# A change to a kernel

A Trainium2 kernel in Tile for eight cores. Each change is traced through the code before it is run; then its result is given, and at the end why.

## The inputs

From the reference program:

~~~python
kernel_name = 'mk_recurrent_d2_jaxref_r8_94a98e'
~~~

The reference program's inputs, by name, type and shape, before any split over the cores:

~~~text
L0_attn_x: bfloat16 [8, 512, 128]
L0_attn_Wq: bfloat16 [128, 128]
L0_attn_Wk: bfloat16 [128, 128]
L0_attn_Wv: bfloat16 [128, 128]
L0_attn_Wo: bfloat16 [128, 128]
L0_ffn_gate_w: bfloat16 [8, 128]
L0_ffn_expert_w: bfloat16 [8, 128, 128]
L1_attn_Wq: bfloat16 [128, 128]
L1_attn_bq: bfloat16 [128]
L1_attn_Wk: bfloat16 [128, 128]
L1_attn_bk: bfloat16 [128]
L1_attn_Wv: bfloat16 [128, 128]
L1_attn_bv: bfloat16 [128]
L1_attn_Wo: bfloat16 [128, 128]
L1_attn_bo: bfloat16 [128]
L1_attn_slopes: bfloat16 [16]
L1_ffn_Wg: bfloat16 [128, 8]
L1_ffn_W1: bfloat16 [8, 128, 256]
L1_ffn_W2: bfloat16 [8, 256, 128]
~~~

## The kernel

This version passes the check below. Parts that the changes do not touch are left out, as marked.

~~~python
import numpy as np
import concourse.bass as bass
from concourse import mybir
from concourse.kernels.custom_comms.mesh import tile_mesh_allgather_device
F = mybir.ActivationFunctionType
A = mybir.AluOpType
X = mybir.AxisListType.X
f32 = mybir.dt.float32
f16 = mybir.dt.float16
bf16 = mybir.dt.bfloat16
T = 4
SC = float(1.0 / np.sqrt(8.0))
# ... lines 13 to 15 left out
def _consts():
# ... lines 17 to 28 left out
    ident = np.eye(128, dtype=np.float32)
    i32 = np.tile(np.eye(32, dtype=np.float32), (4, 1))
    MK = np.zeros((32, 4, 128), np.float32)
    MT = np.zeros((32, 4, 128), np.float32)
    n = np.arange(128)
    for c in range(4):
        for p in range(32):
            MT[p, c] = np.where(n > 32 * c + p, NEG, 0)
            MK[p, c] = np.where(32 * c + p > n, NEG, 0)
    a16 = ident.astype(np.float16)
    b16 = np.concatenate([m.reshape(128, 512) for m in (KH, KL, QH, QL)], 1).astype(np.float16)
    c16 = np.concatenate([i32, np.tile(MK.reshape(32, 512), (4, 1)), np.tile(MT.reshape(32, 512), (4, 1))], 1).astype(np.float16)
# ... lines 41 to 49 left out
    pref = np.tile(np.arange(8, 0, -1, dtype=np.float32), (128, 4))
# ... lines 51 to 57 left out
def kernel(tc, ins, outs):
# ... lines 59 to 62 left out
    from collections import deque
    from contextlib import ExitStack
    with ExitStack() as es:
        cp = es.enter_context(tc.sbuf_pool(name="const", bufs=1))
        wk = es.enter_context(tc.sbuf_pool(name="work", bufs=3))
        pp = es.enter_context(tc.sbuf_pool(name="probs", bufs=12))
        psS = es.enter_context(tc.psum_pool(name="psS", bufs=3))
        psT = es.enter_context(tc.psum_pool(name="psT", bufs=2))
        psH = es.enter_context(tc.psum_pool(name="psH", bufs=3))
        dr = es.enter_context(tc.tile_pool(name="dr", bufs=1, space=bass.MemoryType.DRAM))
        def mm(out, lhsT, rhs, start, stop, **kw):
# ... lines 74 to 79 stand in the diff
        xv = ins["L0_attn_x"][0].rearrange("(t p) d -> p t d", p=128)
        sp.dma_start(out=x[:, 0, :], in_=xv[:, 0, :])
        ct = [cp.tile(list(m.shape), f32 if k >= 3 else f16, name=f"cst{k}") for k, m in enumerate(cs)]
        a16, b16, c16, a32, b32, c32 = ct
        wraw = [cp.tile([128, 4, 128], bf16, name=f"wraw{L}") for L in range(2)]
        act.dma_start(out=a16[:], in_=dc[0][:])
        sp.dma_start(out=wraw[0][:, 0, :], in_=ins["L0_attn_Wq"][:, :])
# ... lines 87 to 101 left out
        ident16 = a16[:, 0:128]
        KH, KL, QH, QL = [b16[:, 512 * k:512 * k + 512].rearrange("p (g n) -> p g n", g=4) for k in range(4)]
        i32 = c16[:, 0:32]
        MT = c16[:, 544:1056].rearrange("p (c n) -> p c n", c=4)
        MK = c16[:, 32:544].rearrange("p (c n) -> p c n", c=4)
# ... lines 107 to 125 left out
        for b in range(4):
            sp.dma_start(out=bx[32 * b + 24:32 * b + 26, 2, :], in_=sv[b].unsqueeze(0).to_broadcast([2, 4]))
        wg = cp.tile([128, 8], bf16, name="wg")
        sp.dma_start(out=wg[:], in_=ins["L1_ffn_Wg"][:, :])
# ... lines 130 to 133 left out
        act.preload_act_table(F.Exp)
        identb = cp.tile([128, 128], bf16, name="identb")
        mhalf = cp.tile([128, 1], f32, name="mhalf")
        dve.memset(mhalf[:], -0.5)
        st8 = {}
        for L in range(2):
            st8[L] = dict(
                hi=cp.tile([128, T, 128], f16, name=f"xnhi{L}"),
                lo=cp.tile([128, T, 128], f16, name=f"xnlo{L}"),
                Qa=cp.tile([128, 4, 512], f16, name=f"Qa{L}"),
                Ka=cp.tile([128, 4, 512], f16, name=f"Ka{L}"),
                VA=cp.tile([128, T, 16, 32], f16, name=f"VA{L}"),
                g2=cp.tile([128, T, 128], f32, name=f"g2{L}"),
                CB=cp.tile([128, 32, 128], f16, name=f"CB{L}"),
                XM=cp.tile([128, 8, T, 128], f16, name=f"XM{L}"),
                cd=dr.tile([32, 128], f16, name=f"cd{L}"),
            )
        s0, s1 = st8[0], st8[1]
        x1 = cp.tile([128, T, 128], f32, name="x1")
        x2 = cp.tile([128, T, 128], bf16, name="x2")
        HC = cp.tile([128, 16, 512], f16, name="HC")
# ... lines 155 to 157 left out
        QB = cp.tile([128, 4], f32, name="QB")
        KC = cp.tile([128, 4, 512], f32, name="KC")
        cbias = cp.tile([128, 128], f32, name="cbias")
        NM = 4
        Mt = [cp.tile([128, 4, 32], f16, name=f"Mt{k}") for k in range(NM)]
        for k in range(NM):
# ... lines 164 to 170 stand in the diff
            w = cp.tile([128, 3, 128], bf16, name=f"wT{L}")
            act.copy(w[:], ps[:, 0:384].rearrange("p (k n) -> p k n", k=3))
            if L == 0:
                v = ps[:, 0:256].rearrange("p (k n two) -> p k n two", k=2, two=2)
                o = wsw[:].rearrange("p k (n two) -> p k n two", two=2)
                dve.tensor_copy(o[:, :, :, 0], v[:, :, :, 1])
# ... lines 177 to 182 stand in the diff
                for k in range(2):
                    pool.tensor_copy(wx[:, k, :, 0:8], w[:, k, :].rearrange("p (h r) -> p h r", r=8))
                yield
                sl32 = cp.tile([128, 4], f32, name="sl32")
                pool.tensor_scalar(out=sl32[:], in0=bx[:, 2, :], scalar1=float(np.sqrt(8.0)), scalar2=None, op0=A.mult)
                slh = cp.tile([128, 4], f16, name="slh")
                pool.tensor_copy(slh[:], sl32[:])
                pool.tensor_tensor(out=sl32[:], in0=sl32[:], in1=slh[:], op=A.subtract)
                pool.tensor_scalar(out=sl32[:], in0=sl32[:], scalar1=onesc[:, 3:4], scalar2=None, op0=A.mult)
                sh = cp.tile([128, 4], f32, name="sh")
                pool.tensor_scalar(out=sh[:], in0=slh[:], scalar1=onesc[:, 2:3], scalar2=None, op0=A.mult)
                pool.tensor_tensor(out=QB[:], in0=sh[:], in1=sl32[:], op=A.add)
                pool.tensor_tensor(out=QB[:], in0=QB[:], in1=bx[:, 0, :], op=A.add)
                kb = cp.tile([128, 4], f32, name="kb")
# ... lines 197 to 203 stand in the diff
                pool.memset(hal[:], 0.5)
                yield
                mm(ps[:, :128], bvB[:], woT[1][:], True, False)
# ... lines 207 to 212 stand in the diff
            st = wk.tile([128, 6], f32, name="st")
            dve.bn_stats(out=st[:], in_=xin)
            mv = wk.tile([128, 2], f32, name="mv")
            dve.bn_aggr(out=mv[:], in_=st[:])
            ve = wk.tile([128, 1], f32, name="ve")
            dve.tensor_scalar(out=ve[:], in0=mv[:, 1:2], scalar1=1e-5, scalar2=None, op0=A.add)
            rs = wk.tile([128, 1], f32, name="rs")
            pool.tensor_tensor(out=rs[:], in0=ve[:], in1=mhalf[:], op=A.pow)
            yield
# ... lines 222 to 236 stand in the diff
            yield
            vp = ps[:, :128].rearrange("p (h r) -> p h r", r=8)
# ... lines 239 to 248 stand in the diff
                mm(o, w, s["lo"][:, t, :], False, True)
            yield
            eng = dve if fast else pool
            hi = wk.tile([128, 2, 128], f16, name="qkhi")
            lo = wk.tile([128, 2, 128], f16, name="qklo")
            ta = wk.tile([128, 2, 128], f32, name="ta")
            tb = wk.tile([128, 2, 128], f32, name="tb")
            cb = cosT[:, sl].unsqueeze(1).to_broadcast([128, 2, 128])
# ... lines 257 to 262 stand in the diff
            eng.tensor_tensor(out=lo[:], in0=ta[:], in1=hi[:], op=A.subtract)
# ... lines 264 to 270 stand in the diff
                        mm(o, H[:, g, :], hi[:, k, :], True, False)
                        mm(o, Lo[:, g, :], lo[:, k, :], False, True)
                    yield
                    pv = ps.rearrange("p (g n) -> p g n", g=2)
                    gs = slice(half * 2, half * 2 + 2)
                    if k == 0:
                        act.copy(s["Qa"][:, gs, sl], pv)
# ... lines 278 to 283 stand in the diff
            s = s1
# ... lines 285 to 291 stand in the diff
                        w = wx[:, k, 4 * g:4 * g + 4, :].rearrange("p b r -> p (b r)")
                        mm(o, w, s["hi"][:, t, :], True, False)
                        mm(o, w, s["lo"][:, t, :], False, True)
                    yield
                    gs = slice(half * 2, half * 2 + 2)
                    pv = ps.rearrange("p (g n) -> p g n", g=2)
                    if k == 1:
                        dve.tensor_tensor(out=s["Ka"][:, gs, sl], in0=pv, in1=KC[:, gs, sl], op=A.add)
                    else:
# ... lines 301 to 354 stand in the diff
            ov = ot[:, 0:72].rearrange("p (g c) -> p g c", c=36)
            rD = wk.tile([128, 2, 4], f32, name="rD")
            dve.reciprocal(rD[:], ov[:, :, 32:36])
            dve.tensor_tensor(
# ... lines 359 to 373 stand in the diff
            g2 = st8[L]["g2"][:, t, :]
            if L == 1:
                dve.tensor_tensor(out=s[:], in0=ps[:, :128], in1=cbias[:], op=A.add)
                dve.tensor_tensor(out=s[:], in0=s[:], in1=g2, op=A.mult)
                dve.tensor_tensor(out=x2[:, t, :], in0=s[:], in1=x1[:, t, :], op=A.add)
# ... lines 379 to 384 stand in the diff
            mx = wk.tile([128, T], f32, name="mx")
            dve.tensor_reduce(out=mx[:, :n], in_=gs, axis=X, op=A.max)
            eq = wk.tile([128, T, 8], f32, name="eq")
            dve.tensor_tensor(out=eq[:, :n], in0=gs, in1=bc(mx[:, :n]), op=A.is_equal)
            dve.tensor_tensor(out=eq[:, :n], in0=eq[:, :n], in1=pref[:, :n], op=A.mult)
            m2 = wk.tile([128, T], f32, name="m2")
            dve.tensor_reduce(out=m2[:, :n], in_=eq[:, :n], axis=X, op=A.max)
            oh = wk.tile([128, T, 8], f32, name="oh")
            dve.tensor_tensor(out=oh[:, :n], in0=eq[:, :n], in1=bc(m2[:, :n]), op=A.is_equal)
# ... lines 394 to 404 stand in the diff
            yield
            cbv = s["CB"][:].rearrange("p (t e) n -> p t e n", e=8)
            for e in range(8):
                pool.tensor_tensor(out=s["XM"][:, e, t0:t0 + n], in0=s["hi"][:, t0:t0 + n], in1=cbv[:, t0:t0 + n, e, :], op=A.mult)
# ... lines 409 to 415 stand in the diff
                mm(o, s["lo"][:, t, :], w, False, True)
            return ps[:, 0:8 * n].rearrange("p (t e) -> p t e", e=8)
        def silu2(L, t, y):
            s = st8[L]
            th = wk.tile([128, 128], f32, name="th")
# ... lines 421 to 449 stand in the diff
            for e in range(8):
                mm(y, s0["XM"][:, e, t, :], ewT[:, e, :], False, e == 7)
                if e == 3:
                    yield
# ... lines 454 to 465 stand in the diff
            gs2 = gs2[:, :n]
            dve.scalar_tensor_tensor(out=gs2, in0=oh1[:, :n], scalar=-1e30, in1=gs, op0=A.mult, op1=A.add)
            m2, oh2 = top1(gs2, n)
            dd = wk.tile([128, T], f32, name="dd")
            dve.tensor_tensor(out=dd[:, :n], in0=m2[:, :n], in1=m1[:, :n], op=A.subtract)
            yield
            ee = wk.tile([128, T], f32, name="ee")
            act.activation(ee[:, :n], dd[:, :n], F.Exp)
            yield
            w1 = wk.tile([128, T], f32, name="w1")
            dve.tensor_scalar(out=w1[:, :n], in0=ee[:, :n], scalar1=1.0, scalar2=None, op0=A.add)
            dve.reciprocal(w1[:, :n], w1[:, :n])
            w2 = wk.tile([128, T], f32, name="w2")
            dve.tensor_tensor(out=w2[:, :n], in0=ee[:, :n], in1=w1[:, :n], op=A.mult)
            cc = wk.tile([128, T, 8], f32, name="cc")
            dve.tensor_tensor(out=oh1[:, :n], in0=oh1[:, :n], in1=bc(w1[:, :n]), op=A.mult)
            dve.tensor_tensor(out=oh2[:, :n], in0=oh2[:, :n], in1=bc(w2[:, :n]), op=A.mult)
            dve.tensor_tensor(out=cc[:, :n], in0=oh1[:, :n], in1=oh2[:, :n], op=A.add)
            yield
# ... lines 485 to 496 stand in the diff
                if k % 4 == 3:
                    yield
            yield from silu2(1, t, y)
        def send(t0, n):
            ev = cp.tile([128, 8, n * 128], bf16, name=f"every{t0}")
            tile_mesh_allgather_device(tc, ev[:], x2[:, t0:t0 + n, :].rearrange("p t d -> p (t d)"), "R p f -> S p R f", replica_groups=[list(range(8))])
# ... lines 503 to 604 stand in the diff
~~~

## The check

Each version is built for the chip and then run in the instruction-level simulator with its race detector on. The run must end, and the outputs must be finite and agree with the reference within bounds. A version can fail by a data race, a semaphore race, a deadlock, NaN or inf, wrong values, a read of memory that it has not written, or a refusal by the build. The simulator fills memory that was never written with NaN and refuses most reads of bytes that still belong to an earlier tile. Tile gives a tile its slot at its first write; tiles of one tag take their slots in the order in which the code first writes them, while other ready work may be reordered; a deadlock over slots is found when the kernel is built.

## Change 1, to the kernel above

~~~diff
--- before.py
+++ after.py
@@ -74,6 +74,14 @@
             return pe.matmul(out, lhsT, rhs, start=start, stop=stop, skip_group_check=True, **kw)
         def mbank(dtype=f32):
             return psH.tile([128, 512 if dtype == f32 else 1024], dtype, tag="h", name="h")
+        credit = [3]
+        def gbank(dtype=f32, n=256):
+            while credit[0] == 0:
+                yield
+            credit[0] -= 1
+            return mbank(dtype)[:, 0:(1024 if dtype == bf16 else n)]
+        def free():
+            credit[0] += 1
         def hbank():
             return psH.tile([128, 512], f32, tag="h", name="h")[:, 0:256]
         x = cp.tile([128, T, 128], bf16, name="x")
@@ -164,7 +172,7 @@
             dve.memset(Mt[k][:], 0.0)
         mi = [0]
         def weights(L):
-            ps = mbank(bf16)
+            ps = yield from gbank(bf16)
             for k in range(4):
                 pe.transpose(ps[:, k * 128:(k + 1) * 128], wraw[L][:, k, :], identb[:])
             yield
@@ -177,6 +185,7 @@
                 dve.tensor_copy(o[:, :, :, 1], v[:, :, :, 0])
             wo = cp.tile([128, 128], f32, name=f"woT{L}")
             act.mul(wo[:], ps[:, 384:512], 0.5)
+            free()
             wT[L], woT[L] = w, wo
             yield
             if L == 1:
@@ -197,7 +206,7 @@
                 pool.tensor_tensor(out=kb[:].rearrange("p (a c) -> p a c", c=2), in0=bx[:, 1, :].rearrange("p (a c) -> p a c", c=2), in1=onesc[:, 0:2].unsqueeze(1).to_broadcast([128, 2, 2]), op=A.add)
                 for g in range(4):
                     pool.tensor_scalar(out=KC[:, g, :], in0=pos, scalar1=kb[:, g:g + 1], scalar2=None, op0=A.add)
-                ps = hbank()
+                ps = yield from gbank()
                 bvB = cp.tile([128, 128], f32, name="bvB")
                 pool.tensor_copy(bvB[:], bvc[:].to_broadcast([128, 128]))
                 hal = cp.tile([128, 128], bf16, name="hal")
@@ -207,6 +216,7 @@
                 mm(ps[:, :128], hal[:], bor[:], False, True)
                 yield
                 dve.tensor_copy(cbias[:], ps[:, :128])
+                free()
         def ln_T(L, t):
             xin = (x if L == 0 else x1)[:, t, :]
             s = st8[L]
@@ -222,15 +232,16 @@
             xn = wk.tile([128, 128], f32, name="xn")
             dve.tensor_scalar(out=xn[:], in0=xin, scalar1=mv[:, 0:1], scalar2=rs[:], op0=A.subtract, op1=A.mult)
             yield
-            ps = hbank()
+            ps = yield from gbank()
             pe.transpose(ps[:, :128], xn[:], ident32)
             yield
             act.copy(s["hi"][:, t, :], ps[:, :128])
             dve.tensor_tensor(out=s["lo"][:, t, :], in0=ps[:, :128], in1=s["hi"][:, t, :], op=A.subtract)
+            free()
             yield
         def v_part(L, t):
             s = st8[L]
-            ps = hbank()
+            ps = yield from gbank()
             mm(ps[:, :128], s["hi"][:, t, :], wT[L][:, 2, :], True, L == 1)
             if L == 0:
                 mm(ps[:, :128], s["lo"][:, t, :], wT[L][:, 2, :], False, True)
@@ -239,10 +250,11 @@
             act.copy(s["VA"][:, t, :, 0:8], vp)
             if L == 0:
                 dve.tensor_tensor(out=s["VA"][:, t, :, 8:16], in0=vp, in1=s["VA"][:, t, :, 0:8], op=A.subtract)
+            free()
         def qkv0(t, fast):
             s = s0
             sl = slice(t * 128, t * 128 + 128)
-            ps = mbank()
+            ps = yield from gbank(n=512)
             for k, w in ((1, wT[0][:, 1, :]), (3, wsw[:, 1, :]), (0, wT[0][:, 0, :]), (2, wsw[:, 0, :])):
                 o = ps[:, k * 128:(k + 1) * 128]
                 mm(o, w, s["hi"][:, t, :], True, False)
@@ -257,6 +269,7 @@
             sb = sinT[:, sl].unsqueeze(1).to_broadcast([128, 2, 128])
             dve.tensor_tensor(out=ta[:], in0=ps[:, 0:256].rearrange("p (k n) -> p k n", k=2), in1=cb, op=A.mult)
             dve.tensor_tensor(out=tb[:], in0=ps[:, 256:512].rearrange("p (k n) -> p k n", k=2), in1=sb, op=A.mult)
+            free()
             eng.tensor_tensor(out=ta[:], in0=ta[:], in1=tb[:], op=A.add)
             yield
             act.copy(hi[:], ta[:])
@@ -264,7 +277,7 @@
             yield
             for k, H, Lo in ((1, KH, KL), (0, QH, QL)):
                 for half in range(2):
-                    ps = hbank()
+                    ps = yield from gbank()
                     for i in range(2):
                         g = half * 2 + i
                         o = ps[:, i * 128:(i + 1) * 128]
@@ -278,6 +291,7 @@
                     else:
                         for i in range(2):
                             act.activation(s["Ka"][:, half * 2 + i, sl], pv[:, i, :], F.Identity, bias=onesc[:, i:i + 1])
+                    free()
             yield
             yield from v_part(0, t)
         def qkv1(t):
@@ -285,7 +299,7 @@
             sl = slice(t * 128, t * 128 + 128)
             for k in (1, 0):
                 for half in range(2):
-                    ps = hbank()
+                    ps = yield from gbank()
                     for i in range(2):
                         g = half * 2 + i
                         o = ps[:, i * 128:(i + 1) * 128]
@@ -301,54 +315,83 @@
                         for i in range(2):
                             g = half * 2 + i
                             act.activation(s["Qa"][:, g, sl], pv[:, i, :], F.Identity, bias=QB[:, g:g + 1])
+                    free()
             yield
             yield from v_part(1, t)
-        def s_head(L, t, half, gl, b, M):
-            Qa, Ka = st8[L]["Qa"], st8[L]["Ka"]
-            sl = slice(t * 128, t * 128 + 128)
-            W = (t + 1) * 128 if L == 0 else 512
+        units = [(L, t, half) for L in range(2) for t in range(T) for half in range(2)]
+        NH = 8 * len(units)
+        LEAD = 10
+        Ms, Q2s, Os, Ps, Ons = {}, {}, {}, {}, {}
+        def slot(n, i):
+            st_ops, st_masks, s_ops, s_masks = [], [], [], []
+            if n is not None:
+                L, t, half = units[n // 8]
+                gl, b = n % 8 // 4, n % 4
+                Ka, Q2 = st8[L]["Ka"], Q2s[n // 8]
+                g = half * 2 + gl
+                nj = t + 1 if L == 0 else T
+                W = nj * 128
+                rg = slice(32 * b, 32 * b + 32)
+                ST = psT.tile([128, 512], f32, tag="T", name="ST")
+                for j in range(nj):
+                    st_ops.append((ST[:, j * 128:(j + 1) * 128], Ka[rg, g, j * 128:(j + 1) * 128], Q2[rg, gl, :], True, not (L == 0 and j == t), b))
+                if L == 0:
+                    for c in range(4):
+                        st_masks.append((ST[:, t * 128 + 32 * c:t * 128 + 32 * c + 32], MT[rg, c, :], i32[rg, :], False, c == 3, b))
+            if i is not None:
+                iL, it, ihalf = units[i // 8]
+                igl, ib = i % 8 // 4, i % 4
+                if i % 8 == 0:
+                    Ms[i // 8] = Mt[i // 8 % NM]
+                M = Ms[i // 8]
+                iW = (it + 1) * 128 if iL == 0 else 512
+                ig = ihalf * 2 + igl
+                irg = slice(32 * ib, 32 * ib + 32)
+                S = psS.tile([128, 512], f32, tag="S", name="S")
+                s_ops.append((S[:, :iW], st8[iL]["Qa"][irg, ig, it * 128:it * 128 + 128], st8[iL]["Ka"][irg, ig, 0:iW], True, iL == 1, ib))
+                if iL == 0:
+                    for c in range(4):
+                        s_masks.append((S[:, it * 128 + 32 * c:it * 128 + 32 * c + 32], MK[irg, c, :], i32[irg, :], False, c == 3, ib))
+            seq = st_ops[:1] + s_ops + st_ops[1:]
+            for k in range(4):
+                seq += st_masks[k:k + 1] + s_masks[k:k + 1]
+            for o, l, r, sta, sto, bb in seq:
+                mm(o, l, r, sta, sto, tile_position=(32 * bb, 0))
+            if i is not None:
+                dve.tensor_reduce(out=M[:, ib, 26 + igl:27 + igl], in_=S[:, :iW], axis=X, op=A.max, negate=True)
+            if n is not None:
+                P = pp.tile([128, 512], f16, name="P")
+                act.activation(P[:, :W], ST[:, :W], F.Exp, scale=SC)
+                Ps[n] = P
+        def q2_gen(u):
+            L, t, half = units[u]
+            ps = yield from gbank()
+            mm(ps[:, :128], Ms[u][:].rearrange("p a b -> p (a b)"), ident16, True, True)
+            yield
+            Q2 = wk.tile([128, 2, 128], f16, name="Q2")
+            dve.tensor_tensor(out=Q2[:], in0=ps[:, :128].unsqueeze(1).to_broadcast([128, 2, 128]), in1=st8[L]["Qa"][:, half * 2:half * 2 + 2, t * 128:t * 128 + 128], op=A.add)
+            Q2s[u] = Q2
+            free()
+        def pv_group(n):
+            u = n // 8
+            L, t, half = units[u]
+            gl = n % 8 // 4
             g = half * 2 + gl
-            rg = slice(32 * b, 32 * b + 32)
-            S = psS.tile([128, 512], f32, tag="S", name="S")
-            mm(S[:, :W], Qa[rg, g, sl], Ka[rg, g, 0:W], True, L == 1, tile_position=(32 * b, 0))
-            if L == 0:
-                for c in range(4):
-                    mm(S[:, t * 128 + 32 * c:t * 128 + 32 * c + 32], MK[rg, c, :], i32[rg, :], False, c == 3, tile_position=(32 * b, 0))
-            dve.tensor_reduce(out=M[:, b, 26 + gl:27 + gl], in_=S[:, :W], axis=X, op=A.max, negate=True)
-        def q2_make(L, t, half, M):
-            sl = slice(t * 128, t * 128 + 128)
-            ps = hbank()
-            mm(ps[:, :128], M[:].rearrange("p a b -> p (a b)"), ident16, True, True)
-            Q2 = wk.tile([128, 2, 128], f16, name="Q2", bufs=3)
-            dve.tensor_tensor(out=Q2[:], in0=ps[:, :128].unsqueeze(1).to_broadcast([128, 2, 128]), in1=st8[L]["Qa"][:, half * 2:half * 2 + 2, sl], op=A.add)
-            return Q2
-        def st_head(L, t, g, gl, b, Q2, between):
-            Ka = st8[L]["Ka"]
-            nj = t + 1 if L == 0 else T
-            W = nj * 128
-            rg = slice(32 * b, 32 * b + 32)
-            ST = psT.tile([128, 512], f32, tag="T", name="ST")
-            for j in range(nj):
-                mm(ST[:, j * 128:(j + 1) * 128], Ka[rg, g, j * 128:(j + 1) * 128], Q2[rg, gl, :], True, not (L == 0 and j == t), tile_position=(32 * b, 0))
-                if j == 0:
-                    between()
-            if L == 0:
-                for c in range(4):
-                    mm(ST[:, t * 128 + 32 * c:t * 128 + 32 * c + 32], MT[rg, c, :], i32[rg, :], False, c == 3, tile_position=(32 * b, 0))
-            P = pp.tile([128, 512], f16, name="P")
-            act.activation(P[:, :W], ST[:, :W], F.Exp, scale=SC)
-            return P
-        def pv_group(L, t, g, Ps, O):
             nj = t + 1 if L == 0 else T
             VA = st8[L]["VA"]
+            if gl == 0:
+                credit[0] -= 1
+                Os[u] = hbank()
+            O = Os[u][:, gl * 128:(gl + 1) * 128]
             for j in range(nj):
                 for b in range(4):
-                    mm(O[32 * b:32 * b + 32, :], VA[:, j, g * 4 + b, :], Ps[b][:, j * 128:(j + 1) * 128], j == 0, j == nj - 1, tile_position=(0, 32 * b))
+                    mm(O[32 * b:32 * b + 32, :], VA[:, j, g * 4 + b, :], Ps[n - 3 + b][:, j * 128:(j + 1) * 128], j == 0, j == nj - 1, tile_position=(0, 32 * b))
         def norm(O, half, On):
             Osb = wk.tile([128, 2, 128], f32, name="Osb")
             act.copy(Osb[:], O.rearrange("p (g n) -> p g n", g=2))
-            yield
-            ot = hbank()
+            free()
+            yield
+            ot = yield from gbank()
             for gl in range(2):
                 mm(ot[:, gl * 36:gl * 36 + 36], Osb[:, gl, :], sel2, True, True)
             yield
@@ -359,15 +402,17 @@
                 out=On[:, half * 64:half * 64 + 64].rearrange("p (g i r) -> p g i r", g=2, r=8),
                 in0=ov[:, :, 0:32].rearrange("p g (i r) -> p g i r", r=8),
                 in1=rD[:].unsqueeze(3).to_broadcast([128, 2, 4, 8]), op=A.mult)
+            free()
             yield
         def post(L, t, On):
-            ps = hbank()
+            ps = yield from gbank()
             pe.transpose(ps[:, :128], On[:], ident32)
             yield
             OT = wk.tile([128, 128], f32, name="OT")
             act.copy(OT[:], ps[:, :128])
-            yield
-            ps = hbank()
+            free()
+            yield
+            ps = yield from gbank()
             mm(ps[:, :128], OT[:], woT[L][:], True, True)
             yield
             s = wk.tile([128, 128], f32, name="s")
@@ -379,6 +424,7 @@
             else:
                 dve.tensor_tensor(out=s[:], in0=ps[:, :128], in1=g2, op=A.mult)
                 dve.tensor_tensor(out=x1[:, t, :], in0=s[:], in1=x[:, t, :], op=A.add)
+            free()
             yield
         def top1(gs, n):
             bc = lambda ap: ap.unsqueeze(2).to_broadcast([128, n, 8])
@@ -394,11 +440,12 @@
             return mx, oh
         def spread(L, oh, t0, n):
             s = st8[L]
-            ps = hbank()
+            ps = yield from gbank()
             pe.transpose(ps[:8 * n, :128], oh[:, :n].rearrange("p t e -> p (t e)"), ident32)
             yield
             cT = wk.tile([32, 128], f16, name="cT")
             dve.tensor_copy(cT[:8 * n, :], ps[:8 * n, :128])
+            free()
             r = slice(8 * t0, 8 * t0 + 8 * n)
             sp.dma_start(out=s["cd"][r], in_=cT[:8 * n, :])
             sp.dma_start(out=s["CB"][:, r], in_=s["cd"][r].unsqueeze(0).to_broadcast([128, 8 * n, 128]))
@@ -409,7 +456,7 @@
                 yield
         def gate(L, w, t0, n):
             s = st8[L]
-            ps = hbank()
+            ps = yield from gbank()
             for t in range(t0, t0 + n):
                 o = ps[:, (t - t0) * 8:(t - t0) * 8 + 8]
                 mm(o, s["hi"][:, t, :], w, True, False)
@@ -421,29 +468,33 @@
             act.activation(th[:], y, F.Tanh, scale=0.5)
             yield
             dve.scalar_tensor_tensor(out=s["g2"][:, t, :], in0=th[:], scalar=1.0, in1=y, op0=A.add, op1=A.mult)
+            free()
             yield
         ewT = cp.tile([128, 8, 128], bf16, name="ewT")
         gwT = cp.tile([128, 8], bf16, name="gwT")
         def ffn0():
-            ps = mbank(bf16)
+            ps = yield from gbank(bf16)
             pe.transpose(ps[:, 0:8], gw[:, :], identb[0:8, 0:8])
             yield
             dve.tensor_copy(gwT[:], ps[:, 0:8])
-            yield
-            gs = gate(0, gwT[:], 0, T)
+            free()
+            yield
+            gs = yield from gate(0, gwT[:], 0, T)
             yield
             mx, oh = top1(gs, T)
+            free()
             yield
             yield from spread(0, oh, 0, T)
             for q in range(2):
-                ps = mbank(bf16)
+                ps = yield from gbank(bf16)
                 for e in range(4):
                     pe.transpose(ps[:, e * 128:(e + 1) * 128], ewraw[:, q * 4 + e, :], identb[:])
                 yield
                 act.copy(ewT[:, q * 4:q * 4 + 4, :], ps[:, 0:512].rearrange("p (e n) -> p e n", e=4))
+                free()
                 yield
         def ffn0_y(t):
-            ps = hbank()
+            ps = yield from gbank()
             y = ps[:, :128]
             mm(y, s0["hi"][:, t, :], ident16, True, False)
             mm(y, s0["lo"][:, t, :], ident16, False, False)
@@ -454,12 +505,13 @@
             yield
             yield from silu2(0, t, y)
         def ffn1(t0, n):
-            gp = gate(1, wg[:], t0, n)
+            gp = yield from gate(1, wg[:], t0, n)
             yield
             bc = lambda ap: ap.unsqueeze(2).to_broadcast([128, n, 8])
             gs = wk.tile([128, T, 8], f32, name="gs")
             gs = gs[:, :n]
             dve.tensor_copy(gs, gp)
+            free()
             m1, oh1 = top1(gs, n)
             yield
             gs2 = wk.tile([128, T, 8], f32, name="gs2")
@@ -485,12 +537,13 @@
             yield from spread(1, cc, t0, n)
             for k in range(16):
                 e, c = k // 2, k % 2
-                ps = mbank()
+                ps = yield from gbank(n=512)
                 mm(ps[:, 0:128 * n], W1[:, e, c * 128:(c + 1) * 128], s1["XM"][:, e, t0:t0 + n].rearrange("p t n -> p (t n)"), True, True)
                 yield
                 act.activation(HC[:, k, t0 * 128:(t0 + n) * 128], ps[:, 0:128 * n], F.Relu)
+                free()
         def ffn1_y(t):
-            ps = hbank()
+            ps = yield from gbank()
             y = ps[:, :128]
             for k in range(16):
                 mm(y, HC[:, k, t * 128:(t + 1) * 128], W2[:, k // 2, k % 2, :], k == 0, k == 15)
@@ -503,102 +556,115 @@
             for t in range(n):
                 sp.dma_start(out=outs[0].rearrange("r (t p) d -> p t r d", p=128)[:, t0 + t], in_=ev[:, :, t * 128:(t + 1) * 128])
             yield
-        q = deque()
-        def add(key, *gens):
-            for gen in gens:
-                q.append((key, gen))
-        def tick(n=1):
-            for _ in range(n):
-                while q:
+        lanes = [deque() for _ in range(4)]
+        done = set()
+        def add(lane, key, gen, *waits):
+            def g():
+                for w in waits:
+                    while w not in done:
+                        yield
+                yield from gen
+                done.add(key)
+            lanes[lane].append(g())
+        def tick(which=(0, 1, 2, 3)):
+            for k in which:
+                lane = lanes[k]
+                while lane:
                     try:
-                        next(q[0][1])
+                        next(lane[0])
                         break
                     except StopIteration:
-                        q.popleft()
+                        lane.popleft()
         def need(key):
-            while any(k == key for k, _ in q):
+            for _ in range(1000):
+                if key in done:
+                    return
                 tick()
+            raise RuntimeError(key)
         def run(*gens):
             for gen in gens:
                 for _ in gen:
                     pass
-        def step(cur, nxt, rate=1):
-            if nxt is not None:
-                M = Mt[mi[0] % NM]
-                mi[0] += 1
-            for k in range(8):
-                gl, b = k // 4, k % 4
-                def between():
-                    if nxt is not None:
-                        s_head(*nxt, gl, (b + 2) % 4, M)
-                if cur is None:
-                    between()
-                else:
-                    (L, t, half), Q2, On = cur
-                    g = half * 2 + gl
-                    if k == 0:
-                        O = hbank()
-                    if b == 0:
-                        Ps = []
-                    Ps.append(st_head(L, t, g, gl, b, Q2, between))
-                    if b == 3:
-                        pv_group(L, t, g, Ps, O[:, gl * 128:(gl + 1) * 128])
-                tick(rate)
-            Q2 = q2_make(*nxt, M) if nxt is not None else None
-            if cur is not None:
-                q.appendleft((None, norm(O, half, On)))
-            return Q2
         E = mybir.EngineType
         es.enter_context(tc.manual_schedule(engines={E.PE, E.Activation, E.DVE}))
-        dve.tensor_copy(identb[:], ident16)
-        run(ln_T(0, 0), weights(0))
         for L in range(2):
             pool.memset(st8[L]["VA"][:].rearrange("p t h r -> p (t h r)").bitcast(f32), 0.0)
             pool.memset(st8[L]["VA"][:, :, :, 16:17], 1.0)
         pool.memset(wx[:].rearrange("p k h r -> p (k h r)").bitcast(f32), 0.0)
+        dve.tensor_copy(identb[:], ident16)
+        run(ln_T(0, 0), weights(0))
         run(qkv0(0, True))
+        done.add("q00")
         for t in range(1, 4):
-            add("ln0", ln_T(0, t))
-            if t == 1:
-                add("qkv01", qkv0(1, False))
-        add("ffn0", weights(1), ffn0())
-        Q2 = step(None, (0, 0, 0), 2)
-        for t in range(T):
-            On = wk.tile([128, 128], f32, name="On")
-            Q2 = step(((0, t, 0), Q2, On), (0, t, 1), 2)
-            if t < 3:
-                need(f"qkv0{t + 1}")
-                if t < 2:
-                    q.insert(1, (f"qkv0{t + 2}", qkv0(t + 2, False)))
-            Q2 = step(((0, t, 1), Q2, On), (0, t + 1, 0) if t < 3 else None, 2)
-            add(f"l0{t}", ffn0_y(t), post(0, t, On), ln_T(1, t), qkv1(t))
-            if t == 2:
-                add("ffn1", ffn1(0, 3))
-                add("ffn1y", *[ffn1_y(k) for k in range(3)])
-        rest = [e for e in q if e[0] in ("ffn1", "ffn1y")]
-        q2 = [e for e in q if e[0] not in ("ffn1", "ffn1y")]
-        q.clear()
-        q.extend(q2)
-        while q:
+            add(1, f"n0{t}", ln_T(0, t))
+            add(1, f"q0{t}", qkv0(t, False))
+        add(2, "w1", weights(1))
+        add(2, "f0", ffn0(), "n03")
+        for t in range(4):
+            add(2, f"y0{t}", ffn0_y(t))
+        add(2, "f1a", ffn1(0, 3), "n12")
+        for t in range(3):
+            add(2, f"y1{t}", ffn1_y(t))
+        add(2, "f1b", ffn1(3, 1), "n13")
+        add(2, "y13", ffn1_y(3))
+        def finish_unit(u):
+            L, t, half = units[u]
+            if half == 0:
+                Ons[L, t] = wk.tile([128, 128], f32, name="On")
+            add(0, f"o{u}", norm(Os[u], half, Ons[L, t]))
+            if half == 1:
+                add(1, f"p{L}{t}", post(L, t, Ons[L, t]), f"o{u}", f"y{L}{t}")
+                if L == 0:
+                    add(1, f"n1{t}", ln_T(1, t))
+                    add(1, f"q1{t}", qkv1(t), "w1")
+                elif t == 2:
+                    add(3, "send", send(0, 3), "p12")
+        si = [0]
+        def s_next(limit):
+            i = si[0]
+            if i >= limit or i >= NH:
+                return None
+            L, t, half = units[i // 8]
+            if L == 0:
+                need(f"q0{t}")
+            elif "q13" not in done:
+                return None
+            si[0] += 1
+            return i
+        q2n = [0]
+        def q2_try():
+            while q2n[0] < len(units) and si[0] >= 8 * q2n[0] + 8:
+                add(0, f"Q{q2n[0]}", q2_gen(q2n[0]))
+                q2n[0] += 1
+        pend = deque()
+        def flush(n):
+            while pend and pend[0] <= n - 2:
+                if pend[0] % 8 == 3:
+                    while credit[0] == 0:
+                        if n < NH:
+                            return
+                        tick()
+                m = pend.popleft()
+                pv_group(m)
+                if m % 8 == 7:
+                    finish_unit(m // 8)
+        for n in range(NH):
+            if n == 64:
+                flush(NH)
+                need("q13")
+            while si[0] < n + LEAD and (n == 0 or n == 64):
+                slot(None, s_next(n + LEAD))
+                tick()
+                q2_try()
+            need(f"Q{n // 8}")
+            i = s_next(n + LEAD + 1)
+            slot(n, i)
+            flush(n)
+            if n % 4 == 3:
+                pend.append(n)
             tick()
-            if rest:
-                for _ in range(2):
-                    try:
-                        next(rest[0][1])
-                    except StopIteration:
-                        rest.pop(0)
-                        break
-        q.extend(rest)
-        add("ffn1", ffn1(3, 1))
-        add("ffn1y3", ffn1_y(3))
-        Q2 = step(None, (1, 0, 0), 1)
-        for t in range(T):
-            On = wk.tile([128, 128], f32, name="On")
-            Q2 = step(((1, t, 0), Q2, On), (1, t, 1), 2)
-            Q2 = step(((1, t, 1), Q2, On), (1, t + 1, 0) if t < 3 else None, 2)
-            add(f"l1{t}", post(1, t, On))
-            if t == 2:
-                add("s", send(0, 3))
-        while q:
-            tick()
+            q2_try()
+        flush(NH + 9)
+        need("send")
+        need("p13")
         run(send(3, 1))
~~~

### Trace

1. Hunks in order.
 - `credit`/`gbank`/`free`: a Python count of 3 over tag "h" (psH, 3 banks).
 - `weights`, `ln_T`, `v_part`, `qkv0`, `qkv1`, `norm`, `post`, `spread`, `gate`, `ffn0`, `ffn0_y`, `ffn1`, `ffn1_y`: each bank is taken by `yield from gbank` and returned by `free()`.
 - `s_head`, `st_head`, `q2_make` become `slot`, `q2_gen` and `pv_group` over 16 units, 128 heads. Tags S (3), T (2), P (12), Q2 (3), `Mt` (4).
 - `silu2` frees its caller's bank.
 - The queue becomes four lanes with `done` keys; the driver is a loop over `n`; the VA and wx memsets move earlier.

2. Is each `free()` after the last reader of its bank? In `weights`, both `act` reads and the two swapped `dve` copies stand before it. In `qkv0`, `ta` and `tb` are read first, and the `eng.tensor_tensor` that follows reads SBUF only. `ffn0` frees after `top1`, which reads `gs` twice. `ffn1` frees after `tensor_copy(gs, gp)`. `silu2` frees after the `scalar_tensor_tensor` that reads `y`. `norm` frees O after `act.copy(Osb...)`, then ot after the multiply. So at most three tiles of tag "h" are live in code order, and the count matches `bufs=3`.

3. Can a generator hold a bank while it asks for another? `qkv0` frees inside the loop before `v_part`; `spread` is entered after `gate`'s bank is freed; `post` frees before its second request. None does. Lanes 0, 1 and 2 hold at most one each, and O takes the rest. Entries that wait on keys hold nothing, because the wait precedes `yield from gen`.

4. Does `pv_group` drive the credit negative? It subtracts only at `gl == 0`, that is m%8 == 3, and `flush` tests `credit[0] == 0` first. For m=3 the earliest flush is n=5. If lanes 0, 1 and 2 hold all three, it returns. Lane 0's Q or ot bank is returned on the next tick, so the delay is a slot or so. Unit u's O is finished at m=8u+7, flush 8u+9, and the tick right after can run `norm`. O of unit u+1 starts at 8u+13. Three unfreed O tiles are excluded, because `need(f"Q{n // 8}")` drains lane 0 past the older norm.

5. Do the P slots suffice? P[0] to P[3] are read at n=5. Without delay about six to eight are live. P[12] is written in slot 12, so a stall of seven flushes would be needed before P runs short, and step 4 bounds it far below that. The three `need` calls in the loop run ticks without advancing n.

6. Do heads use inputs before they are written? i=10 at n=0 is unit 1, t=0, covered by `done.add("q00")`. i=16 at n=6 calls `need("q01")`; i=32 at n=22 calls `need("q02")`; i=48 at n=38 calls `need("q03")`. VA is filled by `v_part` inside the same key. For i=64, `elif "q13" not in done: return None`, so no layer-1 S is issued early. At n=64, `flush(NH)` emits pv for m=63, `finish_unit(7)` queues o7, p03, n13 and q13, and `need("q13")` finds them. The loop then runs si from 64 to 74. At n=127, m=127 is appended, and `flush(NH + 9)` emits it since 127 <= 135.

7. M and Q2. `Q{u}` is queued when `si[0] >= 8u+8`, after all eight reduces are emitted. Q8 comes at si=72 inside the n==64 loop, and Q7 at i=63, n=53. `Mt` returns at unit u+4, i=8u+32, n at least 8u+22, past `need(Q u)`. Q2 of u+3 is queued at n about 8u+21, after the last use of Q2[u] at 8u+7. Three slots are enough.

8. PSUM bits. In layer 0, ST's groups start j=0..t in one bank; in layer 1, j=0..3. The PSUM page of the Trainium skill says a `first_mm` clears bits over the bank and the written quadrants, leaving data. The masks accumulate on columns of j=t, the last started group, and `seq` puts `st_masks` after `st_ops[1:]`. S has one start over `[:iW]`, then its masks. The interleaved instructions go to another bank. O's gl=0 group is complete before gl=1 starts. Row tiles: head n has b=n%4, and S has (n+10)%4. Within one `slot` call they write an S and an ST tile, which are separate banks, so the two-row-tiles-in-one-bank hazard does not arise between these two.

9. On has three slots; does On(0,3) wait for a transpose emitted later? Its first write is in norm of unit 6: finish at n=57, write at about n=59. post(0,0) waits for y00. Lane 1 needs 13 ticks per t, so n03 is done near tick 31; ten ticks precede n=0, which puts it near n=20. `ffn0` has 18 yields and y00 four, so y00 is done near tick 54 and the transpose near n=44. Lane 2 loses a tick when lane 0, lane 1 and O hold the banks, but lane 0 holds for one tick at a time and lane 1 is idle from about tick 40. The margin is about 15 ticks. Correction of scope: layer 1 must be tested too. All p0t precede q13, so On(1,0) to On(1,2) find free slots. On(1,3) is written near n=123; f1a starts during `need("q13")`, y10 ends around n=72 to 80, and p10 follows o9 near n=83. That order is safe.

10. Other keys. f0 waits n03, so hi/lo of all t exist. y0t follow f0 in lane 2. f1a waits n12 and f1b n13. q1t waits w1, which fills wx, KC, QB and wT[1]. p{L}{t} waits for o and y, so g2 and both halves of On are written. send waits p12, and lane 1 is FIFO, so x2 0..2 are written. Final `send(3, 1)` follows `need("p13")`.

11. Moved memsets: VA and wx are zeroed before `v_part` and `weights(1)` write them, in trace order, and the ones column follows the zero fill. `gate` is a generator returning its AP, and both callers use `yield from`. `iW` and `W` are read only under their own conditions. psH, psS and psT still make 8 banks, and SBUF does not grow.

12. Weighing: no fault was met. The riskiest access is the first write of On(0,3) in a three-slot tag, closed by lane 1's `post(L, t, Ons[L, t])` for t=0 being traced about 15 slots earlier. The second is P's reuse under a stalled `flush`, closed by the one-tick bank holds of lane 0. What remains is an uncertain tick count, whose failure would be a slot deadlock. The forecast is a pass.

Verdict before the run: it passes the check (chance of passing: 77 in 100).

### Result

The version passed the check.

## Why change 1 passed

A near version deadlocked:

~~~text
concourse.bass_interp.DeadlockException: Deadlock detected!
Tile h_3021 (needed by I-3022, InstMatmult from kernel.py::74) is waiting for a slot of tag 'h' (without tag= or offset=, a tile's tag is its name) of pool 'psH' (bufs=3); all of that tag's slots are held by h_2984, h_3016, h_3018.
If the tiles on a line above must be live at the same time, raise bufs= for their tag or give some of them another tag.
Core 0, ins I-3025, InstMatmult from kernel.py::74 deadlocked waiting for instruction I-3022, InstMatmult from kernel.py::74 to start in instruction I-3025
[cut]
~~~

From that version to this one (the hunks that bear on the fault; 18 others are left out):

~~~diff
--- before.py
+++ after.py
@@ -75,4 +75,12 @@
         def mbank(dtype=f32):
             return psH.tile([128, 512 if dtype == f32 else 1024], dtype, tag="h", name="h")
+        credit = [3]
+        def gbank(dtype=f32, n=256):
+            while credit[0] == 0:
+                yield
+            credit[0] -= 1
+            return mbank(dtype)[:, 0:(1024 if dtype == bf16 else n)]
+        def free():
+            credit[0] += 1
         def hbank():
             return psH.tile([128, 512], f32, tag="h", name="h")[:, 0:256]
@@ -351,5 +366,5 @@
         def q2_gen(u):
             L, t, half = units[u]
-            ps = hbank()
+            ps = yield from gbank()
             mm(ps[:, :128], Ms[u][:].rearrange("p a b -> p (a b)"), ident16, True, True)
             yield
@@ -357,4 +372,5 @@
             dve.tensor_tensor(out=Q2[:], in0=ps[:, :128].unsqueeze(1).to_broadcast([128, 2, 128]), in1=st8[L]["Qa"][:, half * 2:half * 2 + 2, t * 128:t * 128 + 128], op=A.add)
             Q2s[u] = Q2
+            free()
         def pv_group(n):
             u = n // 8
@@ -365,4 +381,5 @@
             VA = st8[L]["VA"]
             if gl == 0:
+                credit[0] -= 1
                 Os[u] = hbank()
             O = Os[u][:, gl * 128:(gl + 1) * 128]
@@ -373,6 +390,7 @@
             Osb = wk.tile([128, 2, 128], f32, name="Osb")
             act.copy(Osb[:], O.rearrange("p (g n) -> p g n", g=2))
-            yield
-            ot = hbank()
+            free()
+            yield
+            ot = yield from gbank()
             for gl in range(2):
                 mm(ot[:, gl * 36:gl * 36 + 36], Osb[:, gl, :], sel2, True, True)
@@ -447,27 +469,31 @@
             yield
             dve.scalar_tensor_tensor(out=s["g2"][:, t, :], in0=th[:], scalar=1.0, in1=y, op0=A.add, op1=A.mult)
+            free()
             yield
         ewT = cp.tile([128, 8, 128], bf16, name="ewT")
         gwT = cp.tile([128, 8], bf16, name="gwT")
         def ffn0():
-            ps = mbank(bf16)
+            ps = yield from gbank(bf16)
             pe.transpose(ps[:, 0:8], gw[:, :], identb[0:8, 0:8])
             yield
             dve.tensor_copy(gwT[:], ps[:, 0:8])
-            yield
-            gs = gate(0, gwT[:], 0, T)
+            free()
+            yield
+            gs = yield from gate(0, gwT[:], 0, T)
             yield
             mx, oh = top1(gs, T)
+            free()
             yield
             yield from spread(0, oh, 0, T)
             for q in range(2):
-                ps = mbank(bf16)
+                ps = yield from gbank(bf16)
                 for e in range(4):
                     pe.transpose(ps[:, e * 128:(e + 1) * 128], ewraw[:, q * 4 + e, :], identb[:])
                 yield
                 act.copy(ewT[:, q * 4:q * 4 + 4, :], ps[:, 0:512].rearrange("p (e n) -> p e n", e=4))
+                free()
                 yield
         def ffn0_y(t):
-            ps = hbank()
+            ps = yield from gbank()
             y = ps[:, :128]
             mm(y, s0["hi"][:, t, :], ident16, True, False)
@@ -612,4 +640,9 @@
         def flush(n):
             while pend and pend[0] <= n - 2:
+                if pend[0] % 8 == 3:
+                    while credit[0] == 0:
+                        if n < NH:
+                            return
+                        tick()
                 m = pend.popleft()
                 pv_group(m)
~~~

The pass turns on tag `h`, which has three slots. Lanes 0, 1 and 2 can each have a bank open while `pv_group` opens one for O across four more heads, so four live tiles are possible. Two lines prevent this. `while credit[0] == 0:` makes a generator yield before its first write, and the test in `flush` returns (or ticks, when `flush` is called with `NH` or more) before `pv_group` takes its own credit. Each `free()` is traced after the bank's last reader, no generator asks for a second bank while it holds one, and step 4 excludes three unfreed O tiles, so a waiting lane always sees a credit come back.

The near version has the same lanes with plain `hbank()` and `mbank()`. Its message says that `h_3021`, needed by the matmul I-3022, waits while `h_2984`, `h_3016` and `h_3018` hold all three slots. Likely the holders' remaining instructions stand behind that matmul in the engines' scheduled order; the message does not name the generators.

The kernel before the change also used `hbank()`. There `tick` advanced only `q[0]`, so the open banks came from the front generator, one generator interrupted by `q.appendleft`, O, and `q2_make`, which wrote and read its bank at once; the `while q:` loop between the layers also advanced `rest[0]`. That version passed, so three slots sufficed there.

The rule is the slot count, from the code and the message. Tile finds this deadlock while building, so nothing reaches a chip.

The trace in hindsight. The forecast was right. Steps 2 to 4 decided it: frees after the last reader, no second bank requested while one is held, and the credit test before O. Step 5's "about six to eight are live" is false: P[0] to P[5] exist when the group of P[0] to P[3] is read at n=5, so the peak without delay is six. Its seven flushes, n=5 to n=11, recount correctly.

Step 9's yield counts recount as 13, 18 and 4. Its tick positions for On are estimates, since credit waits and `need` calls shift them; the pass settles that the three On slots suffice. It settles the P slots under a delayed `flush` too. No step rested on left-out lines.

To carry over. When a change splits one work queue into several lanes that share a PSUM tag, count the banks open at once over all lanes and the main loop. Check that each new tile waits for a free slot in trace order, and that no holder requests a second one.
